# A change to a kernel

A Trainium2 kernel in Tile. Each change is traced through the code before it is run; then its result is given, and at the end why.

## The inputs

From the reference program:

~~~python
kernel_name = 'mk_seq_postln_d1_jaxref_r8_6560d0'
~~~

The reference program's inputs, by name, type and shape:

~~~text
L0_attn_x: float32 [8, 1024, 128]
L0_attn_in_proj_w: float32 [128, 772]
L0_attn_conv_w: float32 [4, 512]
L0_attn_conv_b: float32 [512]
L0_attn_norm_w: float32 [256]
L0_attn_out_proj_w: float32 [256, 128]
L0_attn_dt_bias: float32 [4]
L0_attn_A_log: float32 [4]
L0_attn_D: float32 [4]
L0_ffn_router_w: float32 [128, 14]
L0_ffn_rms_w: float32 [14, 128]
L0_ffn_w1: float32 [14, 128, 256]
L0_ffn_w2: float32 [14, 256, 128]
L0_ffn_rms_w_s: float32 [2, 128]
L0_ffn_w1_s: float32 [2, 128, 256]
L0_ffn_w2_s: float32 [2, 256, 128]
~~~

## The kernel

This version passes the check below. Parts that the changes do not touch are left out, as marked.

~~~python
from contextlib import ExitStack, nullcontext
import concourse.bass as bass
import concourse.tile as tile
from concourse import mybir
from concourse.masks import make_identity
from concourse._compat import with_exitstack
F32 = mybir.dt.float32
F16 = mybir.dt.float16
BF = mybir.dt.bfloat16
I32 = mybir.dt.int32
U32 = mybir.dt.uint32
AF = mybir.ActivationFunctionType
ALU = mybir.AluOpType
AX = mybir.AxisListType
PSUM = bass.MemoryType.PSUM
P = 128
NCK = 8
LB = P * NCK
NE = 14
XS = 256.0
HS = 4096.0
WS = 4096.0
class Stream:
    def __init__(self, gen, n, tc=None, boost=0):
        self.gen, self.n, self.done, self.alive = gen, float(n), 0, True
        self.tc, self.boost = tc, boost
        self.knot = (0, 0.0)
        self.off = 0.0
    def at(self):
        if self.off:
            return self.off + (1.0 - self.off) * self.done / self.n
        n0, f0 = self.knot
        if self.done < n0:
            return f0 * self.done / n0
        return f0 + (1.0 - f0) * (self.done - n0) / (self.n - n0)
    def step(self):
        try:
            with self.tc.high_priority(offset=self.boost) if self.boost else nullcontext():
                next(self.gen)
            self.done += 1
        except StopIteration:
            self.alive = False
def merge(streams):
    streams = [s for s in streams if s is not None]
    while True:
        live = [s for s in streams if s.alive]
        if not live:
            return
        min(live, key=lambda s: s.at()).step()
@with_exitstack
def mamba_moe_kernel(
# ... lines 52 to 70 left out
    segs=None,
    boosts=(100, 100),
    b3=100,
    fl=0.1,
# ... lines 75 to 79 left out
    offc=0.0,
    gd=True,
    m3=True,
    mt=True,
    L0=3,
    xl=2,
    es=0,
    sq=True,
    mk=False,
    sb=True,
    b9=1000,
    LL=3,
    NL=2,
    pre=(4, 6, 6),
    cs=3,
    ygb=5,
    rb=3,
# ... lines 97 to 104 left out
):
    nc = tc.nc
    NB = x.shape[0]
    if segs is None:
        segs = [2] * ((NB - 2) // 2) + [1] * (2 - NB % 2) if NB > 2 else [1] * NB
    seg_lo = [sum(segs[:i]) for i in range(len(segs))]
    seg_end = [lo + n - 1 for lo, n in zip(seg_lo, segs)]
    seg_of = [i for i, n in enumerate(segs) for _ in range(n)]
    xf = x.rearrange("b l d -> (b l) d")
    of = out.rearrange("b l d -> (b l) d")
    def pool(name, bufs, **kw):
        return ctx.enter_context(tc.tile_pool(name=name, bufs=bufs, **kw))
    cp = pool("const", 1)
    sp = pool("work", 2)
    pp = pool("ps", 1, space=PSUM)
    def psk(name):
        return pp.tile([P, 512], F32, tag="k", name=name, bufs=4)
    def psu(name):
        return pp.tile([P, 512], F32, tag="u", name=name, bufs=1)
    def pst(name):
        return pp.tile([P, 512], F32, tag="t", name=name, bufs=1)
    def mm(o, l, r, start=True, stop=True):
        return nc.tensor.matmul(o, lhsT=l, rhs=r, start=start, stop=stop)
    class Order:
# ... lines 129 to 131 left out
    def table(kind, bi):
        ins = bi.ins
        if Order.cur != kind:
            Order.prev, Order.group, Order.cur = Order.group, [], kind
        info = mybir.DependencyInfo(mybir.DependencyClass.NoSync, mybir.DependencyReason.DATA)
        deps = Order.prev if not Order.group else Order.group[:1]
        for d in deps:
            tc.add_manual_dep(ins, d.name, info, reason="activation table order")
        Order.group.append(ins)
        return bi
    def silu(o, i, scale=1.0):
        return table("S", nc.scalar.activation(o, i, AF.Silu, scale=scale))
    def exp(o, i, scale=1.0):
        return table("E", nc.scalar.activation(o, i, AF.Exp, scale=scale))
    marks = {}
    def behind(key):
        return tc.issue_after(marks[key]) if key in marks else nullcontext()
    B = [dict() for _ in range(NB)]
    def load_x(b):
        xT = B[b]["xT"] = sp.tile([P, 2, 2, 4, P], F16, tag="xT", name=f"xT{b}", bufs=3)
        for h in range(2):
            first = b == 0 and h == 1
            xt = sp.tile([P, 512], F32, tag="cq" if first else "xt", name=f"xt{b}_{h}", bufs=3 if first else 1)
# ... lines 155 to 157 left out
            x16 = sp.tile([P, 2, 512], F16, tag="yt" if first else "x16", name=f"x16_{b}_{h}", bufs=2 if first else 1)
            if b < xl:
                nc.scalar.activation(x16[:, 0, :], xt, AF.Copy, scale=XS)
                nc.vector.scalar_tensor_tensor(x16[:, 1, :], xt, XS, x16[:, 0, :], ALU.mult, ALU.subtract)
            else:
                nc.scalar.activation(xt, xt, AF.Copy, scale=XS)
                nc.scalar.copy(x16[:, 0, :], xt)
                nc.gpsimd.tensor_tensor(x16[:, 1, :], xt, x16[:, 0, :], ALU.subtract)
            marks["x"] = nc.sync.dma_start_transpose(xT[:, h].rearrange("p s c d -> p (s c) d"), x16.rearrange("p s n -> p (s n)")).ins
            yield
    wi_raw = sp.tile([P, 772], F32, tag="act", name="wi_raw", bufs=3)
    first_x = load_x(0)
    next(first_x)
    nc.sync.dma_start(wi_raw, in_w)
    next(first_x)
    ident = cp.tile([P, P], F32, name="ident")
    make_identity(nc, ident)
    cmask = sp.tile([P, P], F32, tag="cq", name="cmask", bufs=3)
    nc.gpsimd.memset(cmask, 1.0)
    nc.gpsimd.affine_select(out=cmask, in_=cmask, compare_op=ALU.is_ge, fill=0.0, base=0, pattern=[[1, P]], channel_multiplier=-1)
    tri_i = cp.tile([P, P], BF, name="tri_i")
    nc.vector.tensor_copy(tri_i, cmask)
    tri_s = cp.tile([P, P], BF, name="tri_s")
    nc.vector.tensor_tensor(tri_s, cmask, ident, ALU.subtract)
    ident_b = cp.tile([P, P], BF, name="ident_b")
    nc.vector.tensor_copy(ident_b, ident)
    negm = cp.tile([P, P], BF, name="negm")
    nc.gpsimd.memset(negm, 0.0)
    nc.gpsimd.affine_select(out=negm, in_=negm, compare_op=ALU.is_ge, fill=-30000.0, base=0, pattern=[[1, P]], channel_multiplier=-1)
    one_c = cp.tile([P, 1], F32, name="one_c")
    nc.vector.memset(one_c, 1.0)
    ones = cp.tile([P, P], BF, name="ones")
    nc.vector.memset(ones, 1.0)
    NR = 36
    sel = cp.tile([NR, 3, 4], BF, name="sel")
    nc.gpsimd.memset(sel, 0.0)
    for s in range(3):
        nc.gpsimd.affine_select(
            out=sel, in_=sel, compare_op=ALU.not_equal, fill=1.0, base=-4 * s, pattern=[[-12, 3], [-1, 4]], channel_multiplier=1
        )
    sel_e = cp.tile([NR, 2, P], BF, name="sel_e")
    nc.vector.tensor_copy(
        sel_e.rearrange("p q (a k) -> p (q a) k", a=2), sel[:, 2, :, None].to_broadcast([NR, 4, 64])
    )
    wi_s = sp.tile([P, 772], F32, tag="act", name="wi_s", bufs=3)
    nc.scalar.activation(wi_s, wi_raw, AF.Copy, scale=WS)
    wi = cp.tile([P, 2, 772], F16, name="wi")
    nc.vector.tensor_copy(wi[:, 0, :], wi_s)
    nc.vector.tensor_tensor(wi[:, 1, :], wi_s, wi[:, 0, :], ALU.subtract)
    dtb = cp.tile([P, 4], F32, name="dtb")
    nc.sync.dma_start(dtb, dt_bias.partition_broadcast(P))
    alog = cp.tile([P, 4], F32, name="alog")
    nc.sync.dma_start(alog, a_log.partition_broadcast(P))
    aneg = cp.tile([P, 4], F32, name="aneg")
    exp(aneg, alog)
    nc.vector.tensor_scalar_mul(aneg, aneg, -1.0)
    cw_raw = cp.tile([P, 4, 4], F32, name="cw_raw")
    for k in range(4):
        nc.sync.dma_start(cw_raw[:, k, :], conv_w[k].rearrange("(c p) -> p c", p=P))
    cw = cp.tile([P, 4, 4], F32, name="cw")
    nc.vector.tensor_scalar_mul(cw, cw_raw, 1.0 / (XS * WS))
    cb = cp.tile([P, 4], F32, name="cb")
    nc.sync.dma_start(cb, conv_b.rearrange("(c p) -> p c", p=P))
    drow = cp.tile([P, 4], F32, name="drow")
    nc.sync.dma_start(drow, d_skip.partition_broadcast(P))
    dvec = cp.tile([P, 2], F32, name="dvec")
    for k in range(2):
        nc.vector.tensor_copy(dvec[64 * k : 64 * k + 64, :], drow[64 * k : 64 * k + 64, k:4:2])
    nw = cp.tile([P, 2], F32, name="nw")
    nc.sync.dma_start(nw, norm_w.rearrange("(c p) -> p c", p=P))
    wo = cp.tile([P, 2, P], F32, name="wo")
# ... lines 229 to 231 left out
    wr_s = cp.tile([P, NE], F32, name="wr_s")
    nc.sync.dma_start(wr_s, router_w)
    nc.vector.tensor_scalar_mul(wr_s, wr_s, WS)
    wr = cp.tile([P, 2, NE], F16, name="wr")
    nc.vector.tensor_copy(wr[:, 0, :], wr_s)
    nc.vector.tensor_tensor(wr[:, 1, :], wr_s, wr[:, 0, :], ALU.subtract)
    rwr = cp.tile([P, NE + 2], F32, name="rwr")
    nc.sync.dma_start(rwr[:, 0:NE], rms_w.rearrange("e d -> d e"))
    nc.sync.dma_start(rwr[:, NE : NE + 2], rms_ws.rearrange("e d -> d e"))
    w1sh = cp.tile([P, 2, 2, 256], F16, name="w1sh")
    wdr = tc.dram_tile([NE * P, 512], F32, name="wdr")
    w2sh = cp.tile([P, 2, 2, P], F32, name="w2sh")
    nc.sync.dma_start(w2sh, w2s.rearrange("e (k p) d -> p e k d", p=P))
    rw4 = cp.tile([P, NE + 2], F32, name="rw4")
    nc.vector.tensor_scalar_mul(rw4, rwr, WS)
    def split_w1(src, ie, hi, lo):
        t = sp.tile([P, 256], F32, tag="yt", name=f"wp{ie}", bufs=2)
        nc.sync.dma_start(t, src)
        nc.scalar.activation(t, t, AF.Copy, scale=rw4[:, ie : ie + 1])
        nc.scalar.copy(hi, t)
        nc.gpsimd.tensor_tensor(lo, t, hi, ALU.subtract)
    def prep_stream():
        for e in range(2):
            split_w1(w1s[e], NE + e, w1sh[:, e, 0, :], w1sh[:, e, 1, :])
            yield
        for e in range(NE):
            w = sp.tile([P, 512], F32, tag="wt", name=f"we{e}", bufs=wb)
            wh = w[:, 0:256].bitcast(F16)
            split_w1(w1[e], e, wh[:, 0:256], wh[:, 256:512])
            nc.sync.dma_start(w[:, 256:512].rearrange("p (k d) -> p k d", d=P), w2[e].rearrange("(k p) d -> p k d", p=P))
            nc.sync.dma_start(wdr[e * P : (e + 1) * P, :], w)
            yield
    iota_i = cp.tile([P, NE], I32, name="iota_i")
    nc.gpsimd.iota(iota_i, pattern=[[1, NE]], base=0, channel_multiplier=0)
    iota_e = cp.tile([P, NE], F32, name="iota_e")
    nc.vector.tensor_copy(iota_e, iota_i)
    zrow = cp.tile([P, 256], F16, name="zrow")
    nc.gpsimd.memset(zrow, 0.0)
    slots = cp.tile([P, NB, 2, NCK], F32, name="slots")
    picks = cp.tile([P, NB, 2, NCK], F32, name="picks")
    gates = cp.tile([P, NB, 2, NCK], F32, name="gates")
    lall = cp.tile([P, 2, NCK, NE], F32, name="lall")
    mx8 = cp.tile([P, 2, NCK, 8], F32, name="mx8")
    magic = cp.tile([P, 16], I32, name="magic")
    nc.gpsimd.memset(magic, 0x5F3759DF)
    rtoks = [cp.tile([P, NCK, P], BF, name=f"rtok{i}") for i in range(1)]
    for r in rtoks:
        nc.gpsimd.memset(r, 0.0)
    xbufs, ybufs, cnts, ntls = [], [], [], []
    for i, n in enumerate(segs):
        nt = (2 * n * LB + NE * (P - 1)) // P
        xbufs.append(tc.dram_tile([nt * P, 256], F16, name=f"xbuf{i}"))
        ybufs.append(tc.dram_tile([nt * P, P], F32, name=f"ybuf{i}"))
        ntls.append(nt)
        ct = cp.tile([P, NE], F32, name=f"cnt{i}")
        nc.gpsimd.memset(ct, 0.0)
        cnts.append(ct)
    sidx = cp.tile([P, NB, 2, NCK], I32, name="sidx")
    resd = tc.dram_tile([NB * LB, P], F32, name="resd")
    def rsqrt(eng, y, a, n):
        t = sp.tile([P, 16], I32, tag="rsq_i", name="rsq_i", bufs=4)[:, 0:n]
        u = sp.tile([P, 16], F32, tag="rsq_u", name="rsq_u", bufs=4)[:, 0:n]
        nc.vector.tensor_scalar(t, a.bitcast(I32), 1, None, ALU.logical_shift_right)
        nc.vector.tensor_tensor(t, magic[:, 0:n], t, ALU.subtract)
        src = t.bitcast(F32)
        for k in range(3):
            eng.tensor_tensor(u, src, src, ALU.mult)
            eng.scalar_tensor_tensor(u, u, -0.5, a, ALU.mult, ALU.mult)
            eng.scalar_tensor_tensor(y, u, 1.5, src, ALU.add, ALU.mult)
            src = y
    tabs, scats = {}, {}
    def st1a(b):
        d = B[b]
        for _ in first_x if b == 0 else load_x(b):
            yield
        xT = d["xT"]
        if b in seg_lo:
            i = seg_lo.index(b)
            with behind("x"):
                nc.sync.dma_start(
                    xbufs[i].rearrange("(k p) d -> p k d", p=P), zrow[:, None, :].to_broadcast([P, ntls[i], 256])
                )
        yield
        pd = psk(f"pdt{b}")
        pdv = pd[:, 0:32].rearrange("p (c h) -> p c h", h=4)
        for c in range(NCK):
            for n, (i, j) in enumerate(((0, 0), (0, 1), (1, 0))):
                mm(pdv[:, c, :], xT[:, c // 4, i, c % 4, :], wi[:, j, 768:772], n == 0, n == 2)
        xd = sp.tile([P, NCK, 4], F32, tag="xd", name=f"xd{b}", bufs=2)
        nc.vector.scalar_tensor_tensor(xd, pdv, 1.0 / (XS * WS), dtb[:, None, :].to_broadcast([P, NCK, 4]), ALU.mult, ALU.add)
        d["xd"] = xd
        yield
    def soft(b):
        d = B[b]
        xd = d["xd"]
        shp = [P, NCK, 4]
        def t(n):
            return sp.tile(shp, F32, tag="sf_" + n, name=f"sf_{n}{b}", bufs=1)
        nab, u = t("nab"), t("u")
        nc.vector.scalar_tensor_tensor(nab, xd, -1.0, xd, ALU.mult, ALU.min)
        exp(u, nab)
        den, rec, s, s2, p = t("den"), t("rec"), t("s"), t("s2"), t("p")
        nc.vector.tensor_scalar_add(den, u, 2.0)
# ... lines 335 to 338 left out
        for k in (13, 11, 9, 7, 5, 3):
            nc.vector.scalar_tensor_tensor(p, p, 1.0 / k, s2, ALU.add, ALU.mult)
        nc.vector.scalar_tensor_tensor(p, p, 1.0, s, ALU.add, ALU.mult)
        mpos = t("mpos")
        nc.vector.tensor_scalar_max(mpos, xd, 0.0)
        dt = sp.tile(shp, F32, tag="dt", name=f"dt{b}", bufs=2)
        nc.vector.scalar_tensor_tensor(dt, p, 2.0, mpos, ALU.mult, ALU.add)
        d["dt"] = dt
        a, r = t("a"), t("r")
        nc.vector.tensor_tensor(a, dt, aneg[:, None, :].to_broadcast(shp), ALU.mult)
        nc.vector.tensor_scalar_max(a, a, -104.0)
        a3 = sp.tile([P, 3, 32], BF, tag="a3", name=f"a3_{b}", bufs=2)
        af, rf = a.rearrange("p c h -> p (c h)"), r.rearrange("p c h -> p (c h)")
        nc.vector.tensor_copy(a3[:, 0, :], af)
        nc.vector.tensor_tensor(rf, af, a3[:, 0, :], ALU.subtract)
        nc.vector.tensor_copy(a3[:, 1, :], rf)
        nc.vector.tensor_tensor(a3[:, 2, :], rf, a3[:, 1, :], ALU.subtract)
        pc = psu(f"pcum{b}")
        for k, w in ((0, tri_i), (1, ones)):
            for n in range(3):
                mm(pc[:, k * 32 : k * 32 + 32], w, a3[:, n, :], n == 0, n == 2)
        cum, tot = (pc[:, k * 32 : k * 32 + 32].rearrange("p (c h) -> p c h", h=4) for k in range(2))
        k3 = sp.tile([P, 3, NCK, 4], F32, tag="k3", name=f"k3_{b}", bufs=1)
        nc.vector.tensor_copy(k3[:, 0], cum)
        nc.vector.tensor_scalar_mul(k3[:, 1], cum, -1.0)
        exp(k3[:, 2], cum)
        wd = t("wd")
        nc.vector.tensor_tensor(wd, tot, k3[:, 0], ALU.subtract)
        ew = sp.tile(shp, F32, tag="ew", name=f"ew{b}", bufs=2)
        exp(ew, wd)
        d["ew"] = ew
        if b >= ex:
            nc.vector.tensor_tensor(ew, ew, dt, ALU.mult)
        et = sp.tile(shp, F32, tag="et", name=f"et{b}", bufs=2)
        exp(et, tot)
        d["et"] = et
        rt = rtoks[0]
        rv = rt[:, :, 0:NR].rearrange("p c (k s h) -> p s k c h", k=3, s=3)
        r3 = sp.tile([P, 3, NCK, 4], F32, tag="r3", name=f"r3_{b}", bufs=1)
        for k in range(3):
            nc.vector.tensor_copy(rv[:, 0, k], k3[:, k])
            nc.vector.tensor_tensor(r3[:, k], k3[:, k], rv[:, 0, k], ALU.subtract)
            nc.vector.tensor_copy(rv[:, 1, k], r3[:, k])
            marks["soft"] = nc.vector.tensor_tensor(rv[:, 2, k], r3[:, k], rv[:, 1, k], ALU.subtract).ins
        rT = sp.tile([P, NCK, P], BF, tag="rT", name=f"rT{b}", bufs=2)
        nc.sync.dma_start_transpose(rT, rt.rearrange("p c r -> p (c r)"))
        d["rT"] = rT
    def decay(b, c):
        d = B[b]
        rT = d["rT"]
        sg = psk(f"seg{b}_{c}")
        if not mk:
            mm(sg, ident_b, negm[:, None, :].to_broadcast([P, 4, P]), True, False)
        mm(sg, rT[0:NR, c, :], sel[:, 1, :, None].to_broadcast([NR, 4, P]), mk, False)
        for h in range(4):
            mm(sg[:, h * P : (h + 1) * P], sel[:, 0, h : h + 1].to_broadcast([NR, P]), rT[0:NR, c, :], False, h == 3)
        dm = sp.tile([P, 4, P], F32, tag="dm", name=f"dm{b}_{c}", bufs=8)
        exp(dm.rearrange("p h i -> p (h i)"), sg)
        d.setdefault("D", {})[c] = dm
    def gate_exp(b):
        t = sp.tile([P, NCK, NE], F32, tag="gl", name=f"gl{b}", bufs=1)
        nc.vector.tensor_tensor(t, lall[:, b % 2], mx8[:, b % 2, :, 0:1].to_broadcast([P, NCK, NE]), ALU.subtract)
        exp(t, t)
        z = sp.tile([P, NCK], F32, tag="gz", name=f"gz{b}", bufs=1)
        nc.vector.tensor_reduce(z, t, AX.X, ALU.add)
        e2 = sp.tile([P, NCK], F32, tag="ge", name=f"ge{b}", bufs=1)
        nc.vector.tensor_tensor(e2, mx8[:, b % 2, :, 1], mx8[:, b % 2, :, 0], ALU.subtract)
        exp(e2, e2)
        den = sp.tile([P, NCK], F32, tag="gd", name=f"gd{b}", bufs=1)
        nc.vector.scalar_tensor_tensor(den, z, 1e-9, e2, ALU.mult, ALU.add)
        nc.vector.tensor_scalar_add(den, den, 1.0)
        nc.vector.reciprocal(gates[:, b, 0, :], den)
        nc.vector.tensor_tensor(gates[:, b, 1, :], gates[:, b, 0, :], e2, ALU.mult)
    def proj(b, h, col, name):
        xT = B[b]["xT"]
        pb = psk(name)
        for n, (i, j) in enumerate(((0, 0), (0, 1), (1, 0))):
            mm(pb, wi[:, j, col : col + P], xT[:, h, i, :, :], n == 0, n == 2)
        return pb
    def st1b(b):
        d = B[b]
        xx = [sp.tile([P, LB], F32, tag="xx", name=f"xx{b}_{q}", bufs=5) for q in range(2)]
        bc = [sp.tile([P, LB], F32, tag="bc", name=f"bc{b}_{q}", bufs=4) for q in range(2)]
        d["x"], d["bc"] = xx, bc
        for q, cv in enumerate(xx + bc):
            if b == 0 and q == 3:
                raw = sp.tile([P, 2, LB], F32, tag="eb", name=f"raw{b}_{q}", bufs=1)[:, 0, :]
            else:
                raw = sp.tile([P, LB], F32, tag="act", name=f"raw{b}_{q}", bufs=3)
            for h in range(2):
                pb = proj(b, h, 256 + q * P, f"pj{b}_{q}_{h}")
                hs = slice(h * 512, (h + 1) * 512)
                nc.scalar.activation(cv[:, hs], pb, AF.Identity, bias=cb[:, q : q + 1], scale=cw[:, 0, q : q + 1])
                nc.scalar.copy(raw[:, hs], pb)
                yield
            for k in range(1, 4):
              with behind("soft") if b < cs else nullcontext():
                nc.vector.scalar_tensor_tensor(cv[:, k:], raw[:, : LB - k], cw[:, k, q : q + 1], cv[:, k:], ALU.mult, ALU.add)
                yield
            if b:
                silu(cv, cv)
            yield
        if b == 0:
            yield
            for cv in xx + bc:
                silu(cv, cv)
            yield
    def zgate(b, h):
        sz = sp.tile([P, 2, 512], F32, tag="sz", name=f"sz{b}_{h}", bufs=1)
        for q in range(2):
            silu(sz[:, q, :], proj(b, h, q * P, f"pz{b}_{h}_{q}"), scale=1.0 / (XS * WS))
        return sz
    def ssd(b):
        d = B[b]
        xx, bc, dt, ew, et, rT = d["x"], d["bc"], d["dt"], d["ew"], d["et"], d["rT"]
        eb = sp.tile([P, 2, LB], F32, tag="eb", name=f"eb{b}", bufs=1)
        for h in range(2):
            for q in range(2):
                pb = psk(f"peb{b}_{h}_{q}")
                mm(pb, sel_e[:, q], rT[0:NR, 4 * h : 4 * h + 4, :])
                nc.scalar.copy(eb[:, q, h * 512 : (h + 1) * 512], pb)
            yield
        S = None
        for c in range(NCK):
            if c % 4 == 1:
                sz = zgate(b, c // 4)
                yield
            cs = slice(c * P, (c + 1) * P)
            tr = pp.tile([P, 4, P], F32, tag="tr", name=f"tr{b}_{c}", bufs=1)
            for q in range(2):
                nc.tensor.transpose(tr[:, q, :], xx[q][:, cs], ident)
            nc.tensor.transpose(tr[:, 2, :], bc[0][:, cs], ident)
            mm(tr[:, 3, :], bc[0][:, cs], bc[1][:, cs])
            if mk:
                cbm = sp.tile([P, P], F32, tag="cbm", name=f"cbm{b}_{c}", bufs=1)
                nc.vector.tensor_tensor(cbm, tr[:, 3, :], tri_i, ALU.mult)
            xd = sp.tile([P, 256], F32, tag="xdt", name=f"xdt{b}_{c}", bufs=2)
            nc.vector.tensor_tensor(
                xd.rearrange("p (h k) -> p h k", h=4),
                tr[:, 0:2, :].rearrange("p q (a k) -> p (q a) k", a=2),
                dt[:, c, :, None].to_broadcast([P, 4, 64]),
                ALU.mult,
            )
            m = sp.tile([P, 4, P], F32, tag="mm", name=f"mm{b}_{c}", bufs=2)
            if mk:
                mi_ = nc.vector.scalar_tensor_tensor(
                    m, d["D"][c], 3e38, cbm[:, None, :].to_broadcast([P, 4, P]), ALU.min, ALU.mult
                )
            else:
                mi_ = nc.vector.tensor_tensor(m, d["D"][c], tr[:, 3:4, :].to_broadcast([P, 4, P]), ALU.mult)
            marks["dve"] = mi_.ins
            if c < NCK - 1:
                bt = sp.tile([P, P], F32, tag="bt", name=f"bt{b}_{c}", bufs=2)
                marks["act"] = nc.scalar.copy(bt, tr[:, 2, :]).ins
            yield
            py = pp.tile([P, 4, P], F32, tag="y", name=f"py{b}_{c}", bufs=1)
            for h in range(4):
                mm(py[(h % 2) * 64 : (h % 2) * 64 + 64, h // 2, :], xd[:, h * 64 : (h + 1) * 64], m[:, h, :])
            if c == 0:
                nc.vector.tensor_copy(eb[:, :, cs], py[:, 0:2, :])
            else:
                for q in range(2):
                    mm(py[:, 2 + q, :], S[:, q * P : (q + 1) * P], bc[1][:, cs])
                nc.vector.tensor_tensor(eb[:, :, cs], py[:, 2:4, :], eb[:, :, cs], ALU.mult)
                nc.vector.tensor_tensor(eb[:, :, cs], py[:, 0:2, :], eb[:, :, cs], ALU.add)
            yield
            if c < NCK - 1:
                xs = sp.tile([P, 256], F32, tag="xs", name=f"xs{b}_{c}", bufs=2)
                if b < ex:
                    marks["pool"] = nc.gpsimd.tensor_tensor(
                        xs.rearrange("p (h k) -> p h k", h=4),
                        xd.rearrange("p (h k) -> p h k", h=4),
                        ew[:, c, :, None].to_broadcast([P, 4, 64]),
                        ALU.mult,
                    ).ins
                else:
                    for h in range(4):
                        nc.scalar.activation(
                            xs[:, h * 64 : (h + 1) * 64],
                            tr[:, h // 2, (h % 2) * 64 : (h % 2) * 64 + 64],
                            AF.Copy,
                            scale=ew[:, c, h : h + 1],
                        )
                pu = psu(f"pu{b}_{c}")
                mm(pu[:, 0:256], bt, xs)
                Sn = sp.tile([P, 256], F32, tag="S", name=f"S{b}_{c}", bufs=2)
                if c == 0:
                    nc.scalar.copy(Sn, pu[:, 0:256])
                else:
                    sd = sp.tile([P, 256], F32, tag="sd", name=f"sd{b}_{c}", bufs=1)
                    (nc.gpsimd if b < es else nc.vector).tensor_tensor(
                        sd.rearrange("p (h k) -> p h k", h=4),
                        S.rearrange("p (h k) -> p h k", h=4),
                        et[:, c, :, None].to_broadcast([P, 4, 64]),
                        ALU.mult,
                    )
                    nc.vector.tensor_tensor(Sn, pu[:, 0:256], sd, ALU.add)
                S = Sn
            yield
            if c % 4 == 3:
                hs = slice((c - 3) * P, (c + 1) * P)
                for q in range(2):
                    nc.vector.scalar_tensor_tensor(xx[q][:, hs], xx[q][:, hs], dvec[:, q : q + 1], eb[:, q, hs], ALU.mult, ALU.add)
                    (nc.gpsimd if b < ey else nc.vector).tensor_tensor(xx[q][:, hs], xx[q][:, hs], sz[:, q, :], ALU.mult)
                yield
    def load_r(b):
        r = B[b]["r"] = sp.tile([P, NCK, P], F32, tag="r", name=f"r{b}", bufs=rb)
        with behind("x"):
            marks["sp"] = nc.sync.dma_start(r, xf[b * LB : (b + 1) * LB, :].rearrange("(c p) d -> p c d", p=P)).ins
    def st3(b):
        d = B[b]
# ... lines 550 to 552 left out
        st = sp.tile([P, NCK, 6], F32, tag="bn", name=f"bn{b}", bufs=2)
        mv = sp.tile([P, NCK, 2], F32, tag="mv", name=f"mv{b}", bufs=2)
        ssq = sp.tile([P, NCK], F32, tag="ssq", name=f"ssq{b}", bufs=2)
        if sq:
            pg = pst(f"pg{b}")
            for h in range(2):
                g2 = sp.tile([P, 2, 512], F32, tag="act", name=f"g2_{b}_{h}", bufs=3)
                for q in range(2):
                    nc.scalar.activation(g2[:, q, :], g[q][:, h * 512 : (h + 1) * 512], AF.Square)
                for c in range(4):
                    for q in range(2):
                        mm(pg[:, 4 * h + c : 4 * h + c + 1], g2[:, q, c * P : (c + 1) * P], one_c, q == 0, q == 1)
                yield
            src = pg[:, 0:NCK]
        else:
            for c in range(0, NCK, 2):
                pg = pst(f"pg{b}_{c}")
                for k in range(4):
                    nc.tensor.transpose(pg[:, k * P : (k + 1) * P], g[k % 2][:, (c + k // 2) * P : (c + k // 2 + 1) * P], ident)
                for k in range(2):
                    pk = pg[:, k * 256 : (k + 1) * 256]
                    nc.scalar.activation(pk, pk, AF.Square, accum_out=ssq[:, c + k : c + k + 1])
                yield
            src = ssq
        rs = sp.tile([P, NCK], F32, tag="rs", name=f"rs{b}", bufs=2)
        nc.vector.tensor_scalar(ssq, src, 1.0 / 256, 1e-5, ALU.mult, ALU.add)
        rsqrt(nc.vector, rs, ssq, NCK)
        yield
        for h in range(2):
            po = pst(f"po{b}_{h}")
            for k in range(4):
                c = 4 * h + k
                cs = slice(c * P, (c + 1) * P)
                for q in range(2):
                    mm(po[:, k * P : (k + 1) * P], g[q][:, cs], wo[:, q, :], q == 0, q == 1)
# ... lines 588 to 593 left out
        av = sp.tile([P, 2, NCK], F32, tag="av", name=f"av{b}", bufs=2)
# ... lines 595 to 597 left out
        ri = sp.tile([P, 2, NCK], F32, tag="ri", name=f"ri{b}", bufs=2)
        rsqrt(nc.vector, ri.rearrange("p a c -> p (a c)"), av.rearrange("p a c -> p (a c)"), 2 * NCK)
        sc = sp.tile([P, 3, NCK], F32, tag="sc", name=f"sc{b}", bufs=3)
# ... lines 601 to 605 left out
        hn16 = sp.tile([P, NCK, 2, P], F16, tag="hn16", name=f"hn16_{b}", bufs=max(segs))
        hnT = sp.tile([P, NCK, 2, P], F16, tag="hnT", name=f"hnT{b}", bufs=2)
# ... lines 608 to 626 left out
        mi = sp.tile([P, NCK, 8], U32, tag="mi", name=f"mi{b}", bufs=2)
# ... lines 628 to 633 left out
        oh = sp.tile([P, 2, NCK, NE], BF, tag="oh", name=f"oh{b}", bufs=1)
# ... lines 635 to 641 left out
        os_ = sp.tile([P, NCK, NE], BF, tag="os", name=f"os{b}", bufs=2)
# ... lines 643 to 652 left out
        base = cnts[seg]
        pe = sp.tile([P, NCK, NE], F32, tag="pe", name=f"pe{b}", bufs=1)
# ... lines 655 to 658 left out
        sl = sp.tile([P, 2, NCK, NE], F32, tag="sl", name=f"sl{b}", bufs=1)
# ... lines 660 to 690 left out
    def st3b(b):
        r, hnT, sc = B[b]["sh"]
        for h in range(2):
            acts = []
            for e in range(2):
                a = sp.tile([P, 2, 512], F32, tag="act", name=f"act{b}_{h}_{e}", bufs=3)
# ... lines 697 to 716 left out
    def seg_table(i):
        nt = ntls[i]
        ci = sp.tile([P, NE], I32, tag="tb_ci", name=f"tb_ci{i}", bufs=1)
        nc.vector.tensor_scalar_add(ci, cnts[i], 127.0)
        nc.vector.tensor_scalar(ci, ci, 7, None, ALU.logical_shift_right)
        ntp = sp.tile([P, NE], F32, tag="tb_ntf", name=f"tb_ntf{i}", bufs=1)
        nc.vector.tensor_copy(ntp, ci)
        one = sp.tile([P, NE], F32, tag="tb_one", name=f"tb_one{i}", bufs=1)
        nc.vector.memset(one, 1.0)
        tcp = sp.tile([P, NE], F32, tag="tb_tcum", name=f"tb_tcum{i}", bufs=1)
        nc.vector.tensor_tensor_scan(tcp, one, ntp, 0.0, ALU.mult, ALU.add)
        tbase = sp.tile([P, NE], F32, tag="tb_base", name=f"tb_base{i}", bufs=1)
        nc.vector.tensor_tensor(tbase, tcp, ntp, ALU.subtract)
        nc.vector.tensor_scalar_mul(tbase, tbase, float(P))
        ki = sp.tile([1, nt], I32, tag="tb_ki", name=f"tb_ki{i}", bufs=1)
        nc.gpsimd.iota(ki, pattern=[[1, nt]], base=0, channel_multiplier=0)
        kf = sp.tile([1, nt], F32, tag="tb_kf", name=f"tb_kf{i}", bufs=1)
        nc.vector.tensor_copy(kf, ki)
        ge = sp.tile([1, nt, NE], BF, tag="coh", name=f"tb_ge{i}", bufs=1)
# ... lines 736 to 738 left out
        ek = sp.tile([1, nt], F32, tag="tb_ek", name=f"tb_ek{i}", bufs=1)
        nc.vector.tensor_reduce(ek, ge, AX.X, ALU.add)
        texp = sp.tile([1, nt], I32, tag="tb_texp", name=f"tb_texp{i}", bufs=2)
# ... lines 742 to 744 left out
    def place(b, tbase):
        bshape = [P, 2 * NCK, NE]
        oh = sp.tile(bshape, F32, tag="coh", name=f"coh{b}", bufs=1)
# ... lines 748 to 754 left out
        df = sp.tile([P, 2 * NCK], F32, tag="df", name=f"df{b}", bufs=1)
# ... lines 756 to 759 left out
    def tiles(i, texp):
        nt, xb, yb = ntls[i], xbufs[i], ybufs[i]
        G = 4
        starts = list(range(0, nt, G))
        pre = {}
        def stage(q):
# ... lines 766 to 777 left out
            hT = sp.tile([P, 2, G * P], F16, tag="hT", name=f"hT{i}_{t0}", bufs=2)
            with behind("sp") if spm else nullcontext():
                tr_ = nc.sync.dma_start_transpose(hT[:, :, 0 : g * P], xb[t0 * P : (t0 + g) * P, :])
            if q == 0 and q0:
                tc.add_manual_dep(
# ... lines 783 to 788 left out
            for sci in scats[i]:
                tc.add_manual_dep(tr_.ins, sci.name, info, reason="reads the scattered rows")
            ws = []
            with tc.issue_after(tr_.ins):
                for k in range(g):
                    w = sp.tile([P, 512], F32, tag="wt", name=f"wt{i}_{t0}_{k}", bufs=wb)
# ... lines 795 to 797 left out
            y = sp.tile([P, G, P], F32, tag="yt", name=f"yt{i}_{t0}", bufs=2)
            pre[q] = (g, hT, ws, y)
        def first(q, t):
# ... lines 801 to 815 left out
            a = sp.tile([P, 4, P], F32, tag="ract", name=f"ra{i}_{t0}_{t}", bufs=2)
# ... lines 817 to 848 left out
    def combs(i, _):
        yb = ybufs[i]
        todo = []
        def gather(b, c):
            late = Order.step >= NB
            yg = sp.tile([P, 2, P], F32, tag="dm" if late else "yg", name=f"yg{b}_{c}", bufs=8 if late else ygb)
            for j in range(2):
              with behind("scat" if "scat" in marks else "pool"):
                nc.gpsimd.indirect_dma_start(
                    out=yg[:, j, :], out_offset=None, in_=yb, in_offset=bass.IndirectOffsetOnAxis(ap=sidx[:, b, j, c : c + 1], axis=0)
                )
            return yg
        def add(b, c, yg, q, st, mv):
            k = c % 4
            with behind("dve"):
                for j in range(2):
                    nc.vector.scalar_tensor_tensor(q[:, k, :], yg[:, j, :], gates[:, b, j, c : c + 1], q[:, k, :], ALU.mult, ALU.add)
                nc.vector.bn_stats(st[:, k, :], q[:, k, :])
                nc.vector.bn_aggr(mv[:, k, :], st[:, k, :])
        def scales(b, h, mv):
            sc = sp.tile([P, 3, 4], F32, tag="csc", name=f"csc{b}_{h}", bufs=2)
            with behind("dve"):
                nc.vector.tensor_scalar_add(sc[:, 0, :], mv[:, :, 1], 1e-5)
                rsqrt(nc.vector, sc[:, 1, :], sc[:, 0, :], 4)
                nc.vector.scalar_tensor_tensor(sc[:, 2, :], mv[:, :, 0], -1.0, sc[:, 1, :], ALU.mult, ALU.mult)
            return sc
# ... lines 875 to 892 left out
        for b in range(seg_lo[i], seg_lo[i] + segs[i]):
            for c in range(NCK):
                h = c // 4
                if c % 4 == 0:
                    late = Order.step >= NB
                    q = sp.tile([P, 4, P], F32, tag="bc" if late else "cq", name=f"cq{b}_{h}", bufs=4 if late else 3)
# ... lines 899 to 902 left out
                    st = sp.tile([P, 4, 6], F32, tag="cbn", name=f"cbn{b}_{h}", bufs=2)
                    mv = sp.tile([P, 4, 2], F32, tag="cmv", name=f"cmv{b}_{h}", bufs=2)
                yg = gather(b, c)
                LAG = LL if Order.step >= NB else L0
# ... lines 907 to 916 left out
        while pend:
# ... lines 918 to 922 left out
            yield
    def S_(f, b, n, boost=0):
        return Stream(f(b), n, tc, boost) if 0 <= b < NB else None
    arr = [lo + n + 1 for lo, n in zip(seg_lo, segs)] + [NB + 2, NB + 3]
    work = {}
    for i, n in enumerate(segs):
        work.setdefault(arr[i], []).append((tiles, i, 2 * (-(-ntls[i] // 2)) + 1, arr[i + 1]))
        work.setdefault(arr[i + 1], []).append((combs, i, NCK * n + max(L0, LL) + NL + 1, arr[i + 2]))
    back = []
    N3 = 18 if sq else 20
    prep = prep_stream()
    def run(gen, n):
        for _ in range(n):
            if next(gen, gen) is gen:
                return
            yield
    for s in range(-2, NB + 3):
        Order.step = s
        if 0 <= s - 1 < NB:
            load_r(s - 1)
        if 0 <= s + 1 < NB and s != 0:
            soft(s + 1)
        if 0 < s < NB:
            for c in range(NCK):
                decay(s, c)
        if 0 <= s - 2 < NB and not (gd and s == NB):
            if gd and s == NB + 1:
                gate_exp(s - 3)
            gate_exp(s - 2)
        st3s = S_(st3, s - 1, N3 + (0 if s - 1 not in seg_end else NCK * segs[seg_of[s - 1]]), b3 if s == NB else boosts[1])
        if st3s is not None:
            st3s.knot = (N3, (fl if s == NB else fx) if s - 1 in seg_end else fn)
            if st3s.n == N3:
                st3s.n = N3 + 0.001
        streams = [S_(ssd, s, 38, boosts[0]), S_(st1b, s + 1, 24), S_(st1a, s + 2, 5), st3s, S_(st3b, s - 2, 18, b9 if s == NB + 1 else 0)]
        if -1 <= s < len(pre) - 1:
            streams.append(Stream(run(prep, pre[s + 1]), pre[s + 1]))
        back += [[f(i, tabs[i]), left, end, "t", off] if f is tiles else [f(i, tabs[i]), left, end, "c"] for f, i, left, end in work.get(s, [])]
        for p in back:
            n = -(-p[1] // (p[2] - s))
            p[1] -= n
            streams.append(Stream(run(p[0], n), n))
            if len(p) == 5:
                streams[-1].off = p.pop()
            if s == NB and p[3] == "c":
                streams[-1].off = offc
        if s == -1:
            first = streams[1].gen
            for _ in range(24):
                next(first)
            if NB > 1:
                for _ in streams[2].gen:
                    pass
                soft(1)
            for c in range(NCK):
                decay(0, c)
            for _ in first:
                pass
            streams = streams[3:]
        merge(streams)
        back = [p for p in back if p[1] > 0]
_INS = [
# ... lines 985 to 1001 left out
def kernel(**inputs):
# ... lines 1003 to 1007 left out
    for name in _INS:
        a = np.ascontiguousarray(inputs[name])
        arrays[f"in_{name}_dram"] = a
        args.append(nc.dram_tensor(f"in_{name}_dram", a.shape, mybir.dt.from_np(a.dtype), kind="ExternalInput").ap())
    shape = inputs["L0_attn_x"].shape
    args.append(nc.dram_tensor("out_0_dram", shape, F32, kind="ExternalOutput").ap())
# ... lines 1014 to 1018 left out
~~~

## The check

Each version is built for the chip and then run in the instruction-level simulator with its race detector on. The run must end, and the outputs must be finite and agree with the reference within bounds. A version can fail by a data race, a semaphore race, a deadlock, NaN or inf, wrong values, a read of memory that it has not written, or a refusal by the build. The simulator fills memory that was never written with NaN and refuses most reads of bytes that still belong to an earlier tile. Tile gives a tile its slot at its first write; tiles of one tag take their slots in the order in which the code first writes them, while other ready work may be reordered; a deadlock over slots is found when the kernel is built. The race detector takes semaphore waits and drains, with what follows from them, as order. Queue order serves between TensorE's matmuls and transposes, except in the row-tile case below; on another engine it does not order a compute instruction's write after an earlier compute instruction's read, whatever the distance. It also counts as data races, when nothing orders them, two engines on one PSUM bank and 32-partition quadrant, reads included; two matmuls from different row tiles of one tiling mode into one bank and quadrant; and two Pool instructions in which different Q7 cores both read or both write the same 16 partitions, the cores being counted from each operand's start partition. A wait on an engine's compute instruction covers its earlier compute instructions. Most reads of SBUF or PSUM bytes last written under another tensor's name are refused, padding included.

## Change 1, to the kernel above

~~~diff
--- before.py
+++ after.py
@@ -82,9 +82,13 @@
     m3=True,
     mt=True,
     L0=3,
+    ca=2,
+    cb_=6,
+    ns=36,
     xl=2,
     es=0,
     sq=True,
+    sqt="ract",
     mk=False,
     sb=True,
     b9=1000,
@@ -181,23 +185,31 @@
     nc.vector.tensor_tensor(tri_s, cmask, ident, ALU.subtract)
     ident_b = cp.tile([P, P], BF, name="ident_b")
     nc.vector.tensor_copy(ident_b, ident)
-    negm = cp.tile([P, P], BF, name="negm")
-    nc.gpsimd.memset(negm, 0.0)
-    nc.gpsimd.affine_select(out=negm, in_=negm, compare_op=ALU.is_ge, fill=-30000.0, base=0, pattern=[[1, P]], channel_multiplier=-1)
+    if not mk:
+        negm = cp.tile([P, P], BF, name="negm")
+        nc.gpsimd.memset(negm, 0.0)
+        nc.gpsimd.affine_select(out=negm, in_=negm, compare_op=ALU.is_ge, fill=-30000.0, base=0, pattern=[[1, P]], channel_multiplier=-1)
     one_c = cp.tile([P, 1], F32, name="one_c")
     nc.vector.memset(one_c, 1.0)
     ones = cp.tile([P, P], BF, name="ones")
     nc.vector.memset(ones, 1.0)
-    NR = 36
-    sel = cp.tile([NR, 3, 4], BF, name="sel")
+    sel = cp.tile([P, 2, 4, 4], BF, name="sel")
     nc.gpsimd.memset(sel, 0.0)
-    for s in range(3):
+    for j in range(3):
         nc.gpsimd.affine_select(
-            out=sel, in_=sel, compare_op=ALU.not_equal, fill=1.0, base=-4 * s, pattern=[[-12, 3], [-1, 4]], channel_multiplier=1
+            out=sel,
+            in_=sel,
+            compare_op=ALU.not_equal,
+            fill=1.0,
+            base=-4 * j,
+            pattern=[[0, 2], [-32, 4], [-1, 4]],
+            channel_multiplier=1,
         )
-    sel_e = cp.tile([NR, 2, P], BF, name="sel_e")
+    nc.vector.tensor_scalar_mul(sel[:, 1], sel[:, 1], -1.0)
+    sel_e = cp.tile([P, 4, 2, P], BF, name="sel_e")
     nc.vector.tensor_copy(
-        sel_e.rearrange("p q (a k) -> p (q a) k", a=2), sel[:, 2, :, None].to_broadcast([NR, 4, 64])
+        sel_e.rearrange("p c q (a k) -> p (c q a) k", a=2),
+        sel[:, 0].rearrange("p c h -> p (c h)")[:, :, None].to_broadcast([P, 16, 64]),
     )
     wi_s = sp.tile([P, 772], F32, tag="act", name="wi_s", bufs=3)
     nc.scalar.activation(wi_s, wi_raw, AF.Copy, scale=WS)
@@ -274,9 +286,8 @@
     mx8 = cp.tile([P, 2, NCK, 8], F32, name="mx8")
     magic = cp.tile([P, 16], I32, name="magic")
     nc.gpsimd.memset(magic, 0x5F3759DF)
-    rtoks = [cp.tile([P, NCK, P], BF, name=f"rtok{i}") for i in range(1)]
-    for r in rtoks:
-        nc.gpsimd.memset(r, 0.0)
+    rtok = cp.tile([P, NCK, 32], BF, name="rtok")
+    nc.gpsimd.memset(rtok, 0.0)
     xbufs, ybufs, cnts, ntls = [], [], [], []
     for i, n in enumerate(segs):
         nt = (2 * n * LB + NE * (P - 1)) // P
@@ -321,7 +332,7 @@
         nc.vector.scalar_tensor_tensor(xd, pdv, 1.0 / (XS * WS), dtb[:, None, :].to_broadcast([P, NCK, 4]), ALU.mult, ALU.add)
         d["xd"] = xd
         yield
-    def soft(b):
+    def soft1(b):
         d = B[b]
         xd = d["xd"]
         shp = [P, NCK, 4]
@@ -358,40 +369,47 @@
             for n in range(3):
                 mm(pc[:, k * 32 : k * 32 + 32], w, a3[:, n, :], n == 0, n == 2)
         cum, tot = (pc[:, k * 32 : k * 32 + 32].rearrange("p (c h) -> p c h", h=4) for k in range(2))
-        k3 = sp.tile([P, 3, NCK, 4], F32, tag="k3", name=f"k3_{b}", bufs=1)
-        nc.vector.tensor_copy(k3[:, 0], cum)
-        nc.vector.tensor_scalar_mul(k3[:, 1], cum, -1.0)
-        exp(k3[:, 2], cum)
-        wd = t("wd")
-        nc.vector.tensor_tensor(wd, tot, k3[:, 0], ALU.subtract)
-        ew = sp.tile(shp, F32, tag="ew", name=f"ew{b}", bufs=2)
-        exp(ew, wd)
-        d["ew"] = ew
+        cs_ = t("cum")
+        nc.vector.tensor_copy(cs_, cum)
+        ewt = sp.tile([P, 2, NCK, 4], F32, tag="ewt", name=f"ewt{b}", bufs=2)
+        nc.vector.tensor_tensor(ewt[:, 0], tot, cs_, ALU.subtract)
+        nc.vector.tensor_copy(ewt[:, 1], tot)
+        d["ewt"] = ewt
+        rv = rtok[:, :, 0:12].rearrange("p c (s h) -> p s c h", s=3)
+        r = t("r2")
+        nc.vector.tensor_copy(rv[:, 0], cs_)
+        nc.vector.tensor_tensor(r, cs_, rv[:, 0], ALU.subtract)
+        nc.vector.tensor_copy(rv[:, 1], r)
+        marks["soft"] = nc.vector.tensor_tensor(rv[:, 2], r, rv[:, 1], ALU.subtract).ins
+        rT = sp.tile([P, 2, P], BF, tag="rT", name=f"rT{b}", bufs=2)
+        nc.sync.dma_start_transpose(rT, rtok.rearrange("p c r -> p (c r)"))
+        d["rT"] = rT
+    def soft2(b):
+        d = B[b]
+        ewt = d["ewt"]
+        exp(ewt, ewt)
         if b >= ex:
-            nc.vector.tensor_tensor(ew, ew, dt, ALU.mult)
-        et = sp.tile(shp, F32, tag="et", name=f"et{b}", bufs=2)
-        exp(et, tot)
-        d["et"] = et
-        rt = rtoks[0]
-        rv = rt[:, :, 0:NR].rearrange("p c (k s h) -> p s k c h", k=3, s=3)
-        r3 = sp.tile([P, 3, NCK, 4], F32, tag="r3", name=f"r3_{b}", bufs=1)
-        for k in range(3):
-            nc.vector.tensor_copy(rv[:, 0, k], k3[:, k])
-            nc.vector.tensor_tensor(r3[:, k], k3[:, k], rv[:, 0, k], ALU.subtract)
-            nc.vector.tensor_copy(rv[:, 1, k], r3[:, k])
-            marks["soft"] = nc.vector.tensor_tensor(rv[:, 2, k], r3[:, k], rv[:, 1, k], ALU.subtract).ins
-        rT = sp.tile([P, NCK, P], BF, tag="rT", name=f"rT{b}", bufs=2)
-        nc.sync.dma_start_transpose(rT, rt.rearrange("p c r -> p (c r)"))
-        d["rT"] = rT
+            nc.vector.tensor_tensor(ewt[:, 0], ewt[:, 0], d["dt"], ALU.mult)
+        d["ew"], d["et"] = ewt[:, 0], ewt[:, 1]
+    def reach(b, h):
+        rT = B[b]["rT"]
+        eb = sp.tile([P, 2, 512], F32, tag="eb", name=f"eb{b}_{h}", bufs=2)
+        for q in range(2):
+            pb = psk(f"peb{b}_{h}_{q}")
+            for k in range(4):
+                mm(pb[:, k * P : (k + 1) * P], sel_e[:, k, q], rT[:, h, :])
+            exp(eb[:, q, :], pb)
+        B[b].setdefault("eb", {})[h] = eb
     def decay(b, c):
         d = B[b]
         rT = d["rT"]
         sg = psk(f"seg{b}_{c}")
         if not mk:
             mm(sg, ident_b, negm[:, None, :].to_broadcast([P, 4, P]), True, False)
-        mm(sg, rT[0:NR, c, :], sel[:, 1, :, None].to_broadcast([NR, 4, P]), mk, False)
+        rc, k = rT[:, c // 4, :], c % 4
+        mm(sg, rc, sel[:, 1, k, :, None].to_broadcast([P, 4, P]), mk, False)
         for h in range(4):
-            mm(sg[:, h * P : (h + 1) * P], sel[:, 0, h : h + 1].to_broadcast([NR, P]), rT[0:NR, c, :], False, h == 3)
+            mm(sg[:, h * P : (h + 1) * P], sel[:, 0, k, h : h + 1].to_broadcast([P, P]), rc, False, h == 3)
         dm = sp.tile([P, 4, P], F32, tag="dm", name=f"dm{b}_{c}", bufs=8)
         exp(dm.rearrange("p h i -> p (h i)"), sg)
         d.setdefault("D", {})[c] = dm
@@ -422,7 +440,7 @@
         d["x"], d["bc"] = xx, bc
         for q, cv in enumerate(xx + bc):
             if b == 0 and q == 3:
-                raw = sp.tile([P, 2, LB], F32, tag="eb", name=f"raw{b}_{q}", bufs=1)[:, 0, :]
+                raw = sp.tile([P, 2, 512], F32, tag="eb", name=f"raw{b}_{q}", bufs=2).rearrange("p a n -> p (a n)")
             else:
                 raw = sp.tile([P, LB], F32, tag="act", name=f"raw{b}_{q}", bufs=3)
             for h in range(2):
@@ -448,18 +466,33 @@
         for q in range(2):
             silu(sz[:, q, :], proj(b, h, q * P, f"pz{b}_{h}_{q}"), scale=1.0 / (XS * WS))
         return sz
+    def phase_a(b):
+        for c in range(4, NCK):
+            decay(b, c)
+        reach(b, 1)
+        if 0 <= b - 2:
+            gate_exp(b - 2)
+        if b + 1 < NB:
+            soft1(b + 1)
+    def phase_b(b):
+        if b + 1 < NB:
+            soft2(b + 1)
+            for c in range(4):
+                decay(b + 1, c)
+            reach(b + 1, 0)
     def ssd(b):
         d = B[b]
-        xx, bc, dt, ew, et, rT = d["x"], d["bc"], d["dt"], d["ew"], d["et"], d["rT"]
-        eb = sp.tile([P, 2, LB], F32, tag="eb", name=f"eb{b}", bufs=1)
-        for h in range(2):
-            for q in range(2):
-                pb = psk(f"peb{b}_{h}_{q}")
-                mm(pb, sel_e[:, q], rT[0:NR, 4 * h : 4 * h + 4, :])
-                nc.scalar.copy(eb[:, q, h * 512 : (h + 1) * 512], pb)
-            yield
+        xx, bc, dt, ew, et = d["x"], d["bc"], d["dt"], d["ew"], d["et"]
         S = None
         for c in range(NCK):
+            if c == ca:
+                phase_a(b)
+                yield
+            if c == cb_:
+                phase_b(b)
+                yield
+            eb = d["eb"][c // 4]
+            es_ = slice((c % 4) * P, (c % 4 + 1) * P)
             if c % 4 == 1:
                 sz = zgate(b, c // 4)
                 yield
@@ -495,12 +528,12 @@
             for h in range(4):
                 mm(py[(h % 2) * 64 : (h % 2) * 64 + 64, h // 2, :], xd[:, h * 64 : (h + 1) * 64], m[:, h, :])
             if c == 0:
-                nc.vector.tensor_copy(eb[:, :, cs], py[:, 0:2, :])
+                nc.vector.tensor_copy(eb[:, :, es_], py[:, 0:2, :])
             else:
                 for q in range(2):
                     mm(py[:, 2 + q, :], S[:, q * P : (q + 1) * P], bc[1][:, cs])
-                nc.vector.tensor_tensor(eb[:, :, cs], py[:, 2:4, :], eb[:, :, cs], ALU.mult)
-                nc.vector.tensor_tensor(eb[:, :, cs], py[:, 0:2, :], eb[:, :, cs], ALU.add)
+                nc.vector.tensor_tensor(eb[:, :, es_], py[:, 2:4, :], eb[:, :, es_], ALU.mult)
+                nc.vector.tensor_tensor(eb[:, :, es_], py[:, 0:2, :], eb[:, :, es_], ALU.add)
             yield
             if c < NCK - 1:
                 xs = sp.tile([P, 256], F32, tag="xs", name=f"xs{b}_{c}", bufs=2)
@@ -538,7 +571,7 @@
             if c % 4 == 3:
                 hs = slice((c - 3) * P, (c + 1) * P)
                 for q in range(2):
-                    nc.vector.scalar_tensor_tensor(xx[q][:, hs], xx[q][:, hs], dvec[:, q : q + 1], eb[:, q, hs], ALU.mult, ALU.add)
+                    nc.vector.scalar_tensor_tensor(xx[q][:, hs], xx[q][:, hs], dvec[:, q : q + 1], eb[:, q, :], ALU.mult, ALU.add)
                     (nc.gpsimd if b < ey else nc.vector).tensor_tensor(xx[q][:, hs], xx[q][:, hs], sz[:, q, :], ALU.mult)
                 yield
     def load_r(b):
@@ -556,12 +589,14 @@
         if sq:
             pg = pst(f"pg{b}")
             for h in range(2):
-                g2 = sp.tile([P, 2, 512], F32, tag="act", name=f"g2_{b}_{h}", bufs=3)
+                g2 = []
                 for q in range(2):
-                    nc.scalar.activation(g2[:, q, :], g[q][:, h * 512 : (h + 1) * 512], AF.Square)
+                    t = sp.tile([P, 512], F32, tag=sqt, name=f"g2_{b}_{h}_{q}", bufs={"ract": 2, "cq": 3, "yt": 2, "act": 3}[sqt])
+                    nc.scalar.activation(t, g[q][:, h * 512 : (h + 1) * 512], AF.Square)
+                    g2.append(t)
                 for c in range(4):
                     for q in range(2):
-                        mm(pg[:, 4 * h + c : 4 * h + c + 1], g2[:, q, c * P : (c + 1) * P], one_c, q == 0, q == 1)
+                        mm(pg[:, 4 * h + c : 4 * h + c + 1], g2[q][:, c * P : (c + 1) * P], one_c, q == 0, q == 1)
                 yield
             src = pg[:, 0:NCK]
         else:
@@ -940,13 +975,10 @@
         Order.step = s
         if 0 <= s - 1 < NB:
             load_r(s - 1)
-        if 0 <= s + 1 < NB and s != 0:
-            soft(s + 1)
-        if 0 < s < NB:
-            for c in range(NCK):
-                decay(s, c)
-        if 0 <= s - 2 < NB and not (gd and s == NB):
-            if gd and s == NB + 1:
+        if s == -1:
+            soft1(0)
+        if NB + (1 if gd else 0) <= s < NB + 2:
+            if gd and NB > 1:
                 gate_exp(s - 3)
             gate_exp(s - 2)
         st3s = S_(st3, s - 1, N3 + (0 if s - 1 not in seg_end else NCK * segs[seg_of[s - 1]]), b3 if s == NB else boosts[1])
@@ -954,7 +986,7 @@
             st3s.knot = (N3, (fl if s == NB else fx) if s - 1 in seg_end else fn)
             if st3s.n == N3:
                 st3s.n = N3 + 0.001
-        streams = [S_(ssd, s, 38, boosts[0]), S_(st1b, s + 1, 24), S_(st1a, s + 2, 5), st3s, S_(st3b, s - 2, 18, b9 if s == NB + 1 else 0)]
+        streams = [S_(ssd, s, ns, boosts[0]), S_(st1b, s + 1, 24), S_(st1a, s + 2, 5), st3s, S_(st3b, s - 2, 18, b9 if s == NB + 1 else 0)]
         if -1 <= s < len(pre) - 1:
             streams.append(Stream(run(prep, pre[s + 1]), pre[s + 1]))
         back += [[f(i, tabs[i]), left, end, "t", off] if f is tiles else [f(i, tabs[i]), left, end, "c"] for f, i, left, end in work.get(s, [])]
@@ -973,9 +1005,7 @@
             if NB > 1:
                 for _ in streams[2].gen:
                     pass
-                soft(1)
-            for c in range(NCK):
-                decay(0, c)
+            phase_b(-1)
             for _ in first:
                 pass
             streams = streams[3:]
~~~

### Trace

1. Hunks in order.
 - Parameters `ca=2`, `cb_=6`, `ns=36`, `sqt="ract"`.
 - `negm` only if `not mk`. `sel` becomes [P,2,4,4], `sel_e` [P,4,2,P].
 - `rtok` is [P,8,32], one buffer.
 - `soft` splits into `soft1` (tags sf_cum, sf_r2, ewt, rT; PSUM "u") and `soft2`. k3, r3, ew, et and wd go.
 - `reach` fills "eb" ([P,2,512], bufs 2) through PSUM "k". `decay` contracts over 128 rows.
 - `raw0_3` uses the new "eb" shape.
 - `phase_a`/`phase_b` run inside `ssd`, which indexes `eb` by `es_`.
 - `st3` squares go to tag "ract", two tiles per half.
 - The driver loses the head-of-step `soft`/`decay` calls and moves `gate_exp`. The step s=-1 calls `phase_b(-1)`.

2. Does `sel` pick the right rows? The value tested is p - 4j - 32c - h, and it is filled with 1 where zero. So row 32c+4j+h is chosen, for j in 0..2, by plane 0 and plane 1 alike (step 0). `tensor_scalar_mul(sel[:, 1], sel[:, 1], -1.0)` negates plane 1. The pattern has 2*4*4 = 32 elements, the tile's free size. `rtok` column is 32c + 4s + h. The transpose of [128,256] into `rT[P,2,P]` puts column 128*hf+p at partition p, block hf. Chunk c=5 has column 160+4s+h, so block 1, p = 32+4s+h. `decay` uses `rT[:, c // 4, :]` and `k = c % 4` = 1, which selects 32+4j+h. This agrees.

3. Are all 128 rows of `rT` defined? `nc.gpsimd.memset(rtok, 0.0)` covers columns 12..31 of each chunk, and `rv[:, 0..2]` cover 0..11. Unselected rows meet zeros in `sel` with finite values. No NaN arises.

4. Are the signs and sums in `decay` right? The first matmul gives the mask. The second has stationary `rc` and moving plane 1: -cum_j per head. The four others have stationary +1 selectors and moving `rc`: +cum_i. Only the mask matmul has start True, over all 512 columns, so later ones accumulate. For `reach`, each of four 128-column matmuls is a complete group; the Trainium skill (PSUM) says `first_mm` clears bits, not data, so earlier columns keep their values for `exp`.

5. Does `sel_e` keep head order? The flattening (c q a) matches (c h) with h = 2q+a, and partition 64a+k of plane q receives head 2q+a. `exp(eb[:, q, :], pb)` gives exp(cum), formerly the third split. cum is at most 0, so nothing overflows.

6. Are `ew` and `et` ready? `soft1` writes `ewt[:, 0] = tot - cs_` and `ewt[:, 1] = tot`; `soft2` takes exp in place, then multiplies plane 0 by dt if b >= ex. Trip b=0: `soft1(0)` at the head of s=-1, after `st1a(0)` at s=-2; `soft2(0)` in `phase_b(-1)`. Middle, b=3: `soft1(3)` at c=2 of `ssd(2)`, `soft2(3)` at c=6; xd3 came from `st1a(3)` in step 1. Last: `b + 1 < NB` stops both. ewt, dt and rT have two slots; block b+1 takes the slot of b-1, whose last readers lie in the finished `ssd(b-1)`.

7. Slots of "eb": raw0_3, eb0_0, eb0_1, eb1_0, and so on. The 24 `next(first)` calls are 6 per q times 4, so raw0_3's conv reads are written before `phase_b(-1)`. eb0_1 (c=2 of `ssd(0)`) takes raw's slot. eb1_0 (c=6) takes eb0_0's, last read in the c==3 block. eb1_1 takes eb0_1's, last read at c==7. No tile waits for a reader that is later in code.

8. Slots of "dm" (8): dm(b,4..7) arrive at c=2 in the slots of dm(b-1,4..7), already consumed. dm(b+1,0..3) arrive at c=6 in the slots of dm(b,0..3), read at c 0..3. `d["D"][4]` is first read two chunks after c=2. The late gathers use "dm" only at `Order.step >= NB`, when no `ssd` remains.

9. Can "u" (one bank) jam? The order is pu(b,1), pcum(b+1), pu(b,2). pcum is read by `cs_`, the subtract and `tensor_copy(ewt[:, 1], tot)`, all in `soft1`, with no later dependence. Each "k" tile of `decay` and `reach` is read by the exp just behind it, and the table edges in `table` point back in code order. `marks["soft"]` edges also point backward.

10. Are gates complete? `gate_exp(b - 2)` in `phase_a(b)` follows `st3(b-2)` of step b-1; `lall[:, b%2]` is not overwritten until `st3(b)` in step b+1. The last `phase_a` does NB-3; s=NB+1 does NB-2 and NB-1. Combs of a segment ending at L start at L+3 at the earliest (arr of the next), while `gate_exp(L)` is in step L+2. For L=NB-2 combs start at NB+1, and the gate is at that step's head. No unwritten gate is read.

11. Single `rtok`: `soft1(b+1)` overwrites it after the transpose of block b. Tile tracks the DMA's read and the DVE writes. Every transpose printed is on `nc.sync`, so the silent corruption between two streams that the Trainium skill (DMA) describes does not occur.

12. Operands: no GpSimd instruction gets PSUM. `tensor_tensor(ewt[:, 0], tot, cs_)` has one PSUM input; that is why cum is copied first, as the Trainium skill (PSUM) has a second PSUM tensor input read as zeros. The `eb` combinations have one PSUM input each. The 0-stride broadcasts are matmul operands from SBUF.

13. Space: rtok drops 1536 B, rT 3072 B, k3 and r3 768 B; sel_e gains 1536 B. "eb" stays 8192 B, and "ract" keeps 2 x 2048 B. Growth is none.

14. Could "ract" deadlock? `first` writes a [P,4,P] tile with two slots, and a tile can be pending across a yield when `st3` asks for two more. g2_0 takes one; g2_1 waits for the pending tile's readers in `second`. If those needed the single "t" bank already held by `pg`, a cycle would exist: `pg` needs g2_1 before it can be read. With "k" or "u" there is no such edge in the printed lines. The tags used in `second` are left out, so this stays open. The squares themselves are released by `pg` matmuls that need only `one_c` and "t".

15. Names and shapes: `t` and `g2` in `st3` are local lists and tiles of [P,512]; `g2[q][:, c * P : (c + 1) * P]` stays within 512. In `soft1` the rebinding `r = t("r2")` follows `rf`'s creation, so the earlier view is unaffected. `eb[:, q, :]` matches 512 columns of `hs`.

16. Weighing: layout, lifetimes and order close on printed lines. The riskiest moved access is eb1_0 reusing eb0_0's slot at c=6, closed by the `c % 4 == 3` block that reads half 0 earlier. The one open possibility is a slot cycle over "ract" and "t", not shown. The forecast is that it passes, with a build-time deadlock as the most likely failure.

Verdict before the run: it passes the check (chance of passing: 73 in 100).

### Result

The version passed the check.

## Why change 1 passed

A near version failed with a data race:

~~~text
PsumBankConflict: PSUM bank conflict (core 0): PE WRITE(peb0_0_0_456) and the earlier PE WRITE(peb0_0_0_456) both use PSUM bank 1, partitions 0-31, and nothing orders them: the earlier instruction is PE instruction #182 and engine PE is only synchronized with PE instructions through #156. PSUM collision: two Tensor Engine matmuls from different row tiles (stationary operands at SBUF partitions 0 and 32, tiling mode 32x128) write the same PSUM bank quadrant (partitions 0-127 and 0-127) without ordering. The PE array runs different row tiles of one tiling mode concurrently; on trn2 this is NRT error 1004 (PSUM_COLLISION) at 4 or more fp32 columns per matmul and silently wrong sums at 1-2 colum [cut]
~~~

From that version to this one (the hunks that bear on the fault; one other is left out):

~~~diff
--- before.py
+++ after.py
@@ -194,24 +194,22 @@
     ones = cp.tile([P, P], BF, name="ones")
     nc.vector.memset(ones, 1.0)
-    sel = cp.tile([P, 2, 4], BF, name="sel")
+    sel = cp.tile([P, 2, 4, 4], BF, name="sel")
     nc.gpsimd.memset(sel, 0.0)
-    for k in range(4):
-        for j in range(3):
-            nc.gpsimd.affine_select(
-                out=sel,
-                in_=sel,
-                compare_op=ALU.not_equal,
-                fill=1.0,
-                base=-32 * k - 4 * j,
-                pattern=[[0, 2], [-1, 4]],
-                channel_multiplier=1,
-            )
-    nc.vector.tensor_scalar_mul(sel[:, 1, :], sel[:, 1, :], -1.0)
-    sel_e = cp.tile([P, 2, P], BF, name="sel_e")
+    for j in range(3):
+        nc.gpsimd.affine_select(
+            out=sel,
+            in_=sel,
+            compare_op=ALU.not_equal,
+            fill=1.0,
+            base=-4 * j,
+            pattern=[[0, 2], [-32, 4], [-1, 4]],
+            channel_multiplier=1,
+        )
+    nc.vector.tensor_scalar_mul(sel[:, 1], sel[:, 1], -1.0)
+    sel_e = cp.tile([P, 4, 2, P], BF, name="sel_e")
     nc.vector.tensor_copy(
-        sel_e.rearrange("p q (a k) -> p (q a) k", a=2), sel[:, 0, :, None].to_broadcast([P, 4, 64])
+        sel_e.rearrange("p c q (a k) -> p (c q a) k", a=2),
+        sel[:, 0].rearrange("p c h -> p (c h)")[:, :, None].to_broadcast([P, 16, 64]),
     )
-    def rows(c):
-        return slice(32 * (c % 4), 32 * (c % 4) + 12)
     wi_s = sp.tile([P, 772], F32, tag="act", name="wi_s", bufs=3)
     nc.scalar.activation(wi_s, wi_raw, AF.Copy, scale=WS)
@@ -400,5 +398,5 @@
             pb = psk(f"peb{b}_{h}_{q}")
             for k in range(4):
-                mm(pb[:, k * P : (k + 1) * P], sel_e[rows(k), q], rT[rows(k), h, :])
+                mm(pb[:, k * P : (k + 1) * P], sel_e[:, k, q], rT[:, h, :])
             exp(eb[:, q, :], pb)
         B[b].setdefault("eb", {})[h] = eb
~~~

`reach` writes four matmuls into one PSUM bank, `pb[:, k * P : (k + 1) * P]`. `mm(..., sel_e[:, k, q], rT[:, h, :])` contracts all 128 partitions every time, so every stationary operand starts at partition 0 and only one row tile is used. The chunk is chosen by data: `pattern=[[0, 2], [-32, 4], [-1, 4]]` gives each chunk its own selector columns, zero off rows 32c+4j+h, and `memset(rtok, 0.0)` keeps unused rows finite.

The near version chose by slicing: `rows(k)` started the 12-row operands at partitions 0, 32, 64 and 96. The message names two `peb0_0_0` writes, "stationary operands at SBUF partitions 0 and 32", mode 32x128, one bank; k=0 and k=1 are the likely pair. The columns differ, but the rule is per bank and quadrant: the message, and the Trainium skill (PSUM), say different row tiles may not write one bank together, and queue order does not help.

The near version's `decay` is not printed, and the message names only `peb0_0_0`. The kernel before the change sliced `rT[0:NR, ...]`, always from partition 0, with one matmul per `peb` bank.

On a chip. No chip run of this version is shown, and a pass in the simulator leaves that open.

The trace in hindsight. Step 12 is false in one detail: the added broadcast of `sel[:, 0]` to `[P, 16, 64]` is read by `nc.vector.tensor_copy`, not by a matmul; nothing rests on it. Steps 2 to 5 carry the pass: row 32c+4j+h, zeros elsewhere, 128-row operands. Step 4 treats the four matmuls of `reach` in one bank only for `first_mm` bits; no step asks whether they come from different row tiles, the place where the near version broke, and step 16 names `eb` reuse as riskiest instead. Steps 7 and 13 recount correctly: 6 times 4 yields, and "eb" at 8192 B before and after. Step 14 rests on left-out lines of `second`; the pass settles that no slot cycle over "ract" arises in this build. Step 15 leans partly on left-out lines of `st3`.

To carry over. When several matmuls with short contractions fill one PSUM bank, check the start partition of each stationary operand: starts at 0, 32, 64 and 96 are different row tiles and may collide even on disjoint columns. A full-height operand with zeroed rows stays in one row tile.
